# A change to a kernel

A Trainium2 kernel in raw Bass. Each change is traced through the code before it is run; then its result is given, and at the end why.

## The inputs

From the reference program:

~~~python
kernel_name = 'mk_seq_postln_d1_jaxref_r4_feef26'
_drawn_inputs = setup_inputs
def setup_inputs(seed: int=0):
    np.random.seed(seed)
    _w = jnp.asarray
    def _L0_attn_setup():
        import jax, jax.numpy as jnp
        import numpy as np
        B, N, C = (8, 1024, 256)
        key = jax.random.key(seed)
        k1, k2, k3 = jax.random.split(key, 3)
        x = jax.random.normal(k1, (B, N, C), dtype=jnp.float32)
        w_qkv = jax.random.normal(k2, (3 * C, C), dtype=jnp.float32) * C ** (-0.5)
        w_conv1 = jax.random.normal(k3, (C,), dtype=jnp.float32) * C ** (-0.5)
        return {'x': x, 'w_qkv': w_qkv, 'w_conv1': w_conv1}
    _L0_attn_in = _L0_attn_setup()
    def _L0_ffn_setup():
        import jax, jax.numpy as jnp
        import numpy as np
        D = 256
        H = 192
        E = 8
        K = 2
        NS = 2
        ROUTE_SCALE = 1.0
        def _gated_mlp(x, w1, w2):
            h = x @ w1.T
            y, g = jnp.split(h, 2, axis=-1)
            return y * jax.nn.silu(g) @ w2.T
        key = jax.random.key(seed)
        ks = jax.random.split(key, 6)
        s = 0.02
        return {'x': jax.random.normal(ks[0], (2, 256, D), jnp.float32), 'gate_w': jax.random.normal(ks[1], (E, D), jnp.float32) * s, 'W1': jax.random.normal(ks[2], (E, 2 * H, D), jnp.float32) * s, 'W2': jax.random.normal(ks[3], (E, D, H), jnp.float32) * s, 'Ws1': jax.random.normal(ks[4], (2 * NS * H, D), jnp.float32) * s, 'Ws2': jax.random.normal(ks[5], (D, NS * H), jnp.float32) * s}
    _L0_ffn_in = _L0_ffn_setup()
    _d = {'L0_attn_x': _L0_attn_in['x'], 'L0_attn_w_qkv': _L0_attn_in['w_qkv'], 'L0_attn_w_conv1': _L0_attn_in['w_conv1'], 'L0_ffn_gate_w': _L0_ffn_in['gate_w'], 'L0_ffn_W1': _L0_ffn_in['W1'], 'L0_ffn_W2': _L0_ffn_in['W2'], 'L0_ffn_Ws1': _L0_ffn_in['Ws1'], 'L0_ffn_Ws2': _L0_ffn_in['Ws2']}
    _x0 = _d['L0_attn_x']
    _d['L0_attn_x'] = jax.random.normal(jax.random.fold_in(jax.random.key(seed), 1), (2, 2048, 256), dtype=_x0.dtype)
    del _x0
    return _d
def setup_inputs(seed=0):
    import zlib
    import numpy as np
    out = dict(_drawn_inputs(seed))
    spreads = {}
    factors = {'L0_ffn_gate_w': 8.0,
     'L0_ffn_W1': 8.0,
     'L0_ffn_W2': 8.0,
     'L0_ffn_Ws1': 2.875,
     'L0_ffn_Ws2': 2.794}
    for name, (base, spread) in spreads.items():
        noise = np.random.default_rng([zlib.crc32(name.encode()), seed]).standard_normal(out[name].shape)
        drawn = base * np.exp(spread * noise) if base else spread * noise
        out[name] = jnp.asarray(drawn.astype(out[name].dtype))
    for name, factor in factors.items():
        out[name] = (out[name] * factor).astype(out[name].dtype)
    return out
~~~

## The kernel

This version passes the check below. Parts that the changes do not touch are left out, as marked.

~~~python
from contextlib import ExitStack
import numpy as np
import concourse.bass as bass
import concourse.mybir as mybir
F32 = mybir.dt.float32
F32R = mybir.dt.float32r
I32 = mybir.dt.int32
BF16 = mybir.dt.bfloat16
ALU = mybir.AluOpType
ACT = mybir.ActivationFunctionType
AX = mybir.AxisListType
RMAX = bass.bass_isa.ReduceOp.max
RADD = bass.bass_isa.ReduceOp.add
P = 128
B, N, C = 2, 2048, 256
TB = N // P
NT = B * TB
KC = C // P
E, K, H = 8, 2, 192
F = 2 * H
HS = 384
MC = HS // P
G = 4
GT = G * P
NG = NT // G
# ... lines 26 to 35 left out
CX = C + 2 + E
# ... lines 37 to 39 left out
RING = 1536
# ... lines 41 to 45 left out
LAST = NG - 1
# ... lines 47 to 60 left out
def post_norm_layer(nc, x, w_qkv, w_kv_t, w_conv, gate_t, w1_t, w2_t, ws1_t, ws2_t, out):
    rows_in = nc.dram_tensor("rows_in", [ROWS, CX], F32, kind="Internal").ap()
    rows_out = nc.dram_tensor("rows_out", [OUTS, C], F32, kind="Internal").ap()
    with ExitStack() as ctx:
        def sb(name, shape, dt=F32):
            return ctx.enter_context(nc.sbuf_tensor(name, shape, dt))
        def sem(name):
            return ctx.enter_context(nc.semaphore(name))
        def pair(name):
            return [sem(f"{name}_even"), sem(f"{name}_odd")]
        xs = sb("xs", [P, NT, C])
# ... lines 72 to 74 left out
        ws1hi, ws1lo = (sb(f"ws1{n}", [P, KC, 2 * HS], F32R) for n in ("hi", "lo"))
        ws2hi, ws2lo = (sb(f"ws2{n}", [P, MC, C], F32R) for n in ("hi", "lo"))
        x2 = [sb(f"x2_{n}", [P, G, CX]) for n in range(2)]
        xthi, xtlo = (sb(f"xt{n}", [P, KC, GT], F32R) for n in ("hi", "lo"))
        hthi, htlo = (sb(f"ht{n}", [P, MC, GT], F32R) for n in ("hi", "lo"))
        with nc.sbuf_tensor("bx", [P, 4, GT], F32R) as bx:
# ... lines 81 to 91 left out
        lv = sb("lv", [P, B, TB])
        att = sb("att", [P, C])
        small = sb("small", [P, B, 8])
        bst = sb("bst", [P, G, 6])
        mv = sb("mv", [P, NT, 2])
        rstd = sb("rstd", [P, NT])
        minus = sb("minus", [P, NT])
        row0 = sb("row0", [P, C])
        junk = sb("junk", [P, 2, C])
        sums1 = sb("sums1", [P, C])
        rowsum = sb("rowsum", [P, NT])
        nmean = sb("nmean", [P, NT])
        square = sb("square", [P, NT])
# ... lines 105 to 110 left out
        row = sb("row", [P, 4])
# ... lines 112 to 154 left out
        bank = ctx.enter_context(nc.psum_tensor("bank", [P, 8, 512], F32))
        banks = [bank[:, n] for n in range(8)]
        wq = mix[:, 0, :].rearrange("p (k c) -> p k c", k=KC)
        wv = mix[:, 1, :].rearrange("p (k c) -> p k c", k=KC)
        wkt = mix[:, 2, :].rearrange("p (k c) -> p k c", k=KC)
        sg = [mix[:, n, :] for n in range(2)]
        prod = [mix[:, 2 + n, :] for n in range(2)]
        first = x2[0][:, 0, 0:C]
        wide = [x2[n][:, 1, 0:C] for n in range(B)]
        tall = [x2[0][:, 2, 0:C], junk[:, 0, :]]
        grow = [mix[:, 0, n * C:(n + 1) * C] for n in range(B)]
        tri = sums1[:, 0:P]
        prow = [mix[:, 3, 0:C], sums1[:]]
# ... lines 168 to 175 left out
        padded = work[:, 3 * RING:3 * RING + B * TB * 32].rearrange("p (b t m) -> p b t m", b=B, m=32)
        wvt = work[:, 3 * RING + B * TB * 32:4 * RING].rearrange("p (k c) -> p k c", k=KC)
        agent = padded[:, :, :, 0]
# ... lines 179 to 185 left out
        def last_results(n, k):
            return x2[k][:, 2 * n:2 * n + 2, 0:C] if n < 2 else spare_rows[n - 2][:, k]
        tokf = tok[:].rearrange("p b t -> p (b t)")
        bank_x, bank_h = banks[0:2], [bank[:, 2 + 2 * n:4 + 2 * n] for n in range(2)]
        bank_t, bank_y = banks[6][:, 0:3 * P].rearrange("p (q t) -> p q t", t=P), banks[7]
        s_x = [sem(f"x_loaded{n}") for n in range(NG)]
# ... lines 192 to 205 stand in the diff
        s_lg, s_m = sem("logits"), sem("chosen")
        s_pos, s_slot, s_sc = sem("positions"), sem("slots"), pair("scattered")
        s_lsum, s_top8, s_idx, s_sel, s_place, s_tmp = (
            sem(f"route_{n}") for n in ("logits", "top8", "index", "masks", "places", "terms"))
# ... lines 210 to 239 left out
        DVE = ["g_row", "g", "max", "rcp", "col", "lmax", "mrow", "neg", "prcp", "s_row", "s"]
# ... lines 241 to 243 left out
            return 1 + DVE.index(name)
        def pe_at(name):
            return 1 + PE.index(name)
        def act_at(name):
# ... lines 248 to 256 stand in the diff
        NEWTONS = [(0, 2 * G), (2 * G, 4 * G), (4 * G, 5 * G), (5 * G, 6 * G), (6 * G, 7 * G), (7 * G, NT)]
        MEASURED = {19: (0, 0), 20: (0, 1), 21: (1, 0), 22: (1, 1), 24: (2, 0), 25: (2, 1), 27: (3, 0), 28: (3, 1),
                    31: (4, 0), 32: (4, 1), 36: (5, 0)}
        SCALED = {24: 0, 30: 1, 34: 2}
        FINISHED = {25: (0, 0), 26: (0, 1), 27: (1, 0), 28: (1, 1), 31: (2, 0), 32: (2, 1), 33: (3, 0), 34: (3, 1),
                    35: (4, 0), 36: (4, 1)}
        STATS = [(q, h) for q in range(NG) for h in range(2)]
        def newton_of(t):
# ... lines 265 to 270 stand in the diff
            return banks[3][:, at + k * size:at + (k + 1) * size]
        def hidden(g, m):
            return MC * g + m
# ... lines 274 to 290 left out
            parts, free = bank_t.ap[0], bank_t.ap[-1][0]
            return bass.AP(bank_t.tensor, bank_t.offset, [list(parts), [P * free, used], [P * free, 2], [free, P]])
        def pairs(step):
# ... lines 294 to 300 stand in the diff
        LO = parts(ws1lo, ws2lo, w1lo, w2lo, w2rlo)
        PIECES = len(HI)
        DMAS = [1, 1, 2, 2, 2, 2, 1, 1, 2, 2]
        RAW = [ring[n % 3][:, 0:HI[n].shape[1]] for n in range(PIECES)]
        @block.sync
        def _(sp):
            def load_x(q):
                b, t = q * G // TB, q * G % TB
                sp.dma_start(xs[:, q * G:(q + 1) * G, :],
                             x[b].rearrange("(p j) c -> p j c", j=TB)[:, t:t + G, :]).then_inc(s_x[q], 16)
            def room_for(n):
                if n >= 3:
                    sp.wait_ge(s_wlo, n - 2)
            sp.dma_start(wq, w_qkv[0:C].rearrange("(k p) c -> p k c", p=P)).then_inc(s_wq, 16)
            sp.dma_start(wcol[:], w_conv).then_inc(s_wq, 16)
            for q in range(NP):
                load_x(q)
            sp.dma_start(wkt, w_kv_t[:, 0:C].rearrange("(k p) c -> p k c", p=P)).then_inc(s_wk, 16)
# ... lines 319 to 329 stand in the diff
                for e in range(2):
                    sp.dma_start(RAW[2 + n].rearrange("p (e k f) -> p e k f", e=2, k=KC)[:, e],
                                 w1_t[2 * n + e].rearrange("(k p) f -> p k f", p=P)).then_inc(s_raw[2 + n], 16)
            for n in range(2):
                room_for(6 + n)
                sp.dma_start(RAW[6 + n].rearrange("p (e c) -> p e c", e=4),
                             w2_t[4 * n:4 * n + 4, 0:P].rearrange("e p c -> p e c")).then_inc(s_raw[6 + n], 16)
            for n in range(2):
                room_for(8 + n)
                for h in range(2):
                    sp.dma_start(RAW[8 + n][h * HR:(h + 1) * HR].rearrange("p (e c) -> p e c", e=4),
                                 w2_t[4 * n:4 * n + 4, P:H].rearrange("e p c -> p e c")).then_inc(s_raw[8 + n], 16)
            sp.wait_ge(s_mem, 2)
            for n in range(IDLE):
                sp.dma_start(rows_in[E * CAP + n * P:E * CAP + (n + 1) * P, :], clear[:]).then_inc(s_pad, 16)
            def row_of(b):
                return sp.value_load(brow[0:1, b:b + 1], min_val=0, max_val=ROWS - P)
            def rows_of(j):
                return [row_of(b) for b in range(2 * j, 2 * j + width(j))]
            def load_rows(j, rows):
                if j >= 4:
                    sp.wait_ge(s_bxp, j - 3)
                    sp.wait_ge(s_to, (j - 4) // 2 + 1)
                for b, r in enumerate(rows):
                    sp.dma_start(xq[j // 2 % 2][:, (2 * j + b) % 4], rows_in[bass.ds(r, P), :]).then_inc(s_ld[j % 4], 16)
            sp.wait_ge(s_wlo, PIECES)
            for n in range(2):
                sp.wait_ge(s_sc[n], 16 * K * G * ((FULL_AFTER + 1 - n) // 2))
            sp.wait_ge(s_tbl, 1)
# ... lines 359 to 362 left out
            sp.wait_ge(s_ends, 1)
            for j in range(4, FULL // 2):
                for e in pads.get(j, ()):
                    r = sp.value_load(zrow[0:1, e:e + 1], min_val=0, max_val=ROWS - P)
                    sp.dma_start(rows_in[bass.ds(r, P), :], clear[:]).then_inc(s_pad, 16)
                load_rows(j, known[j - 4])
            sp.wait_ge(s_tbl, 2)
            rows = rows_of(FULL // 2)
            for n in range(2):
                sp.wait_ge(s_sc[n], 16 * K * G * NP)
            sp.wait_ge(s_pad, 16 * (IDLE + E))
# ... lines 374 to 378 left out
            def load_last(n, closed):
                at = TB - 2 * G + 2 * n
                for m in range(4):
                    sp.wait_ge(s_st[m], stored(m, closed))
                for k in range(K):
                    sp.dma_start(last_results(n, k), results[k, B - 1][:, at:at + 2]).then_inc(s_last_in[n][k], 16)
            def store(t, tiles):
                b, j = t // TB, t % TB
                sp.dma_start(out[b].rearrange("(p j) c -> p j c", j=TB)[:, j:j + tiles, :],
                             xs[:, t:t + tiles, :]).then_inc(s_out, 16)
            def store_groups(groups):
                for q in groups:
                    sp.wait_ge(s_fin, 2 * q + 2)
                    store(q * G, G)
            store_groups(range(4))
            for u in range(2):
                sp.wait_ge(s_zev[u], LAST)
            sp.wait_ge(s_keep, 1)
# ... lines 397 to 402 left out
            sp.wait_ge(s_fin, 2 * NG - 1)
            sp.wait_ge(s_last, 1)
            store(NT - G, 2)
            sp.wait_ge(s_last, 2)
            store(NT - 2, 2)
            sp.wait_ge(s_out, 16 * (NG + 1))
        @block.gpsimd
        def _(pool):
# ... lines 411 to 429 stand in the diff
            pool.iota(eota[:], [[1, E]], base=0, channel_multiplier=0, allow_small_or_imprecise_dtypes=True)
            pool.iota(eblock[:], [[CAP // P, E]], base=0, channel_multiplier=0, allow_small_or_imprecise_dtypes=True)
            pool.iota(jcol[:], [[0, 1]], base=0, channel_multiplier=1, allow_small_or_imprecise_dtypes=True)
            pool.iota(token[:], [[N, B], [1, TB]], base=0, channel_multiplier=TB,
# ... lines 434 to 437 left out
            pool.iota(spare[:], [[P, NBK]], base=DUMMY, channel_multiplier=1,
                      allow_small_or_imprecise_dtypes=True).then_inc(s_set, 1)
            pool.wait_ge(s_set, 1)
            pool.tensor_scalar(above[:], ebase[:], -1.0 / P, 0.5 - 0.5 / P, ALU.mult, ALU.add)
            pool.tensor_scalar(under[:], ebase[:], -1.0 / P, 0.5 / P - 0.5, ALU.mult, ALU.add).then_inc(s_set, 1)
            def low(n):
                pool.wait_ge(s_whi, n + 1)
                size = HI[n].shape[1]
                width = size if n < 6 else 2 * P
                for at in (slice(c, c + width) for c in range(0, size, width)):
                    ins = pool.tensor_tensor(LO[n][:, at], RAW[n][:, at], HI[n][:, at].bitcast(F32), ALU.subtract)
                ins.then_inc(s_wlo, 1)
            def token_shift(b):
                pool.wait_ge(s_dot, dot_at("agent", b, TB - 1))
                pool.tensor_tensor(tok2[:, b, :], agent[:, b, :], agent[:, b, :], ALU.subtract).then_inc(s_tsh, 1)
            def token_softmax(b):
                pool.wait_ge(s_trc, b + 1)
# ... lines 455 to 479 stand in the diff
                for t in range(G):
                    if t == 2 and 0 < q < NG - 2:
                        rough_rstd(q + 2)
                    for k in range(K):
                        pool.indirect_dma_start(
                            rows_in[0:E * CAP, :], bass.IndirectOffsetOnAxis(slot[:, q * G + t, k:k + 1], 0),
                            x2[q % 2][:, t, :], None).then_inc(s_sc[q % 2], 16)
                if q == 0:
                    rough_rstd(2)
                elif q < 5:
                    low(5 + q)
            results = rows_out[0:DUMMY].rearrange("(k b p j) c -> k b p j c", k=K, b=B, p=P)
            def add_results(q, k):
                if k:
                    pool.wait_ge(s_got[q], 16)
                pool.dma_start(xs[:, q * G:(q + 1) * G, :], results[k, q * G // TB][:, q * G % TB:q * G % TB + G],
                               accum_op=ALU.add).then_inc(s_got[q], 16)
            def rough_rstd2(n):
# ... lines 498 to 500 left out
                pool.tensor_scalar(ln2[0][:, tiles], mv[:, tiles, 1], EPS, None, ALU.add).then_inc(s_vare, 1)
# ... lines 502 to 506 left out
            def scale_and_shift(n):
                tiles, done = slice(*NEWTONS[n]), 5 * (n - HIDDEN)
                mean, var = mv[:, tiles, 0], ln2[0][:, tiles]
# ... lines 510 to 547 left out
        def _(act):
            def high(n):
                act.wait_ge(s_raw[n], 16 * DMAS[n])
                act.activation(HI[n], RAW[n], ACT.Copy).then_inc(s_whi, 1)
            def token_exp(b):
                act.wait_ge(s_tsh, b + 1)
                act.activation(tok[:, b, :], tok2[:, b, :], ACT.Exp).then_inc(s_tex, 1)
            def channel_exp(b):
                act.wait_ge(s_dve[b], dve("max"))
                if b:
                    act.wait_ge(s_pe[0], pe_at("col"))
                act.activation(att[:], banks[4][:, 0:C], ACT.Exp, bias=small[:, b, 0:1],
                               accum_out=small[:, b, 1:2]).then_inc(s_act[b], 1)
            def value_exp(b):
                act.wait_ge(s_dve[b], dve("neg"))
                act.activation(agent[:, b, :], lv[:, b, :], ACT.Exp, bias=small[:, b, 5:6],
                               accum_out=small[:, b, 6:7]).then_inc(s_act[b], 1)
            def statistics(g, parts=1):
                size = G // parts
                for part in range(parts):
                    tiles = slice(g * G + part * size, g * G + (part + 1) * size)
                    act.wait_ge(s_add, tiles.stop)
# ... lines 570 to 593 stand in the diff
                    act.wait_ge(s_sc[g % 2], 16 * K * G * (g // 2))
                    act.wait_ge(s_zev[1], g - 1)
                for t in range(G):
                    tile = g * G + t
                    ins = act.activation(x2[g % 2][:, t, 0:C], xs[:, tile, :], ACT.Identity,
                                         bias=minus[:, tile:tile + 1], scale=rstd[:, tile:tile + 1])
                ins.then_inc(s_x2, 1)
            def rows_hi(g):
                for k in range(KC):
                    act.wait_ge(s_xtp, KC * g + k + 1)
                    act.activation(xthi[:, k, :], banks[k][:], ACT.Copy).then_inc(s_xhi, 1)
# ... lines 605 to 607 left out
            def hidden_hi(g, m):
                act.wait_ge(s_pr, hidden(g, m) + 1)
                act.activation(hthi[:, chunk(g, m), :], prod[buf(g, m)], ACT.Copy).then_inc(s_hhi, 1)
            def block_hi(j):
                act.wait_ge(s_bxp, j + 1)
                act.activation(bxhi[j % 2][:, 0:C * width(j)], bank_x[j % 2][:, 0:C * width(j)], ACT.Copy).then_inc(s_bxhi, 1)
            act.wait_ge(s_rs, 2)
            for t in range(2):
# ... lines 616 to 628 stand in the diff
                if g != 1:
                    normalise(g + 1)
                hidden_hi(g, 1)
# ... lines 632 to 637 stand in the diff
                    value_exp(1)
# ... lines 639 to 645 stand in the diff
            block_hi(1)
            act.wait_ge(s_x2, LAST)
            act.activation(xs[:, LAST * G:NT, :], x2[LAST % 2][:, :, 0:C], ACT.Copy).then_inc(s_keep, 1)
            def finish_tiles(tiles):
# ... lines 650 to 654 left out
                for t in tiles:
                    ins = act.activation(xs[:, t, :], xs[:, t, :], ACT.Identity, bias=ln2[4][:, t:t + 1],
# ... lines 657 to 660 left out
            def step(i, at):
# ... lines 662 to 666 left out
                if (j := at(-1)) is not None:
                    act.wait_ge(s_bhp, j + 1)
                    act.activation(bhhi[j % 2].rearrange("p (b k) t -> p b k t", b=2)[:, 0:width(j)],
                                   both_sides(width(j)), ACT.Copy).then_inc(s_bhhi, 1)
                if (j := at(0)) is not None and j % 2 == 0:
# ... lines 672 to 674 left out
                    act.activation(exps[:, 0], tanh[:], ACT.Copy, scale=-1.0, bias=1.0).then_inc(s_soft[0], 1)
                if (j := at(-2)) is not None:
# ... lines 677 to 681 left out
                    for b in range(width(j)):
# ... lines 683 to 685 left out
                        ins = act.activation(by[j % 4][:, b * C:(b + 1) * C], result(j, b), ACT.Copy,
# ... lines 687 to 694 left out
            def deviations(n):
                first, last = NEWTONS[n]
                act.wait_ge(s_var, max(stat_at(t // G, t % G // 2) for t in range(first, last)))
                act.activation(ln2[0][:, first:last], mv[:, first:last, 1], ACT.Sqrt, bias=epst[:], scale=0.25).then_inc(s_std, 1)
# ... lines 699 to 710 left out
            act.activation(ln2[4][:, NT - G:NT - G + 1], mv[:, NT - G, 0:1], ACT.Copy, scale=-1.0).then_inc(s_centre, 1)
            act.wait_ge(s_centre, 1)
            act.activation(xs[:, NT - G, :], xs[:, NT - G, :], ACT.Identity,
# ... lines 714 to 716 left out
            act.activation(xs[:, NT - G, :], xs[:, NT - G, :], ACT.Copy, scale=ln2[3][:, NT - G:NT - G + 1]).then_inc(s_fin, 1)
        @block.tensor
        def _(pe):
            pe.wait_ge(s_wq, 32)
            pe.wait_ge(s_a, 1)
# ... lines 722 to 728 stand in the diff
                        pe.wait_ge(s_dot, dot_at(kind, b, t))
                    q = slice(t % 4 * 32, t % 4 * 32 + 32)
                    mm = pe.matmul(bank[q, 0:C], padded[:, b, t, :], xs[:, b * TB + t, :], start=(t < 4),
                                   stop=(t >= TB - 4))
                return mm
            def rows_to_columns(at, rows):
                for k in range(KC):
                    mm = pe.matmul(at[:, k * P:(k + 1) * P], rows[:, k * P:(k + 1) * P], ones[:], start=True, stop=True)
                return mm
            def with_matrix(row, spread, matrix):
                for k in range(KC):
                    mm = pe.matmul(row, spread[:, k * P:(k + 1) * P], matrix[:, k, :], start=(k == 0), stop=(k == KC - 1))
                return mm
            def channel_logits(b):
                pe.wait_ge(s_dve[b], dve("g_row"))
                rows_to_columns(banks[3][:, 0:C], grow[b]).then_inc(s_pe[b], 1)
                pe.wait_ge(s_dve[b], dve("g"))
                pe.wait_ge(s_wk, 16)
                with_matrix(banks[4][:, 0:C], wide[b], wkt).then_inc(s_pe[b], 1)
            def token_column(b):
                pe.wait_ge(s_act[b], act_at("exp"))
                for k in range(KC):
                    mm = pe.matmul(banks[3][:, k * P:(k + 1) * P], att[0:1, k * P:(k + 1) * P], ones[0:1, :],
                                   start=True, stop=True)
                mm.then_inc(s_pe[b], 1)
            def token_row(b):
                pe.wait_ge(s_dve[b], dve("col"))
                pe.wait_ge(s_wv, 16)
                with_matrix(token_bank[b][:, 0:C], wide[b], wv).then_inc(s_pe[b], 1)
            def token_maxima(b):
                pe.wait_ge(s_dve[b], dve("lmax"))
                pe.matmul(max_bank[b][0:1, C:C + P], small[:, b, 2:3], ident[:], start=True, stop=True).then_inc(s_pe[b], 1)
            def token_max(b):
                pe.wait_ge(s_dve[b], dve("mrow"))
                pe.matmul(max_bank[b][:, C + P:C + P + 2], ones[0:1, :], small[0:1, b, 3:4].broadcast_to([1, 2]), start=True,
                          stop=True).then_inc(s_pe[b], 1)
            def token_sums(b):
                pe.wait_ge(s_act[b], act_at("p"))
                weighted_sum(sum_bank[b], b, range(TB))
                pe.matmul(sum_bank[b][:, 2 * C - 2:2 * C], ones[:], small[:, b, 6:7].broadcast_to([P, 2]), start=True,
                          stop=True).then_inc(s_pe[b], 1)
            def spread_token_sums(b, at):
                pe.wait_ge(s_dve[b], dve("s_row"))
                rows_to_columns(at, prow[b]).then_inc(s_pe[b], 1)
            def value(b, at):
                pe.wait_ge(s_dve[b], dve("s"))
                pe.wait_ge(s_wvt, 16)
                with_matrix(at, tall[b], wvt).then_inc(s_pe[b], 1)
            def warm(n, bank):
                for _ in range(n):
                    pe.matmul(bank[:, 0:P], onesb[:], onesb[:], start=True, stop=True)
            weighted_sum(banks[1], 0, range(TB), "agent").then_inc(s_pe[0], 1)
# ... lines 781 to 783 left out
            weighted_sum(banks[2], 1, range(0, EARLY), "agent")
            pe.wait_ge(s_set, 1)
            warm(54, banks[1])
            token_maxima(0)
            warm(6, banks[1])
            token_max(0)
            warm(10, banks[1])
            token_sums(0)
            weighted_sum(banks[2], 1, range(EARLY, EARLY + 3), "agent")
            spread_token_sums(0, banks[3][:, 0:C])
            weighted_sum(banks[2], 1, range(EARLY + 3, TB), "agent").then_inc(s_pe[1], 1)
            value(0, banks[6][:, 0:C])
            warm(24, banks[1])
# ... lines 797 to 811 stand in the diff
                for k in range(KC):
                    for t in range(G):
                        mm = pe.transpose(banks[k][:, t * P:(t + 1) * P], x2[g % 2][:, t, k * P:(k + 1) * P], ident[:])
                    mm.then_inc(s_xtp, 1)
            def logits_of(g):
                if g:
                    pe.wait_ge(s_slot, g)
                pe.wait_ge(s_xt, g + 1)
                if g == LAST:
                    pe.wait_ge(s_zev[1], g)
                for t in range(G):
                    steps = [(xt, k) for xt in (xthi, xtlo) for k in range(KC)]
                    for a, (xt, k) in enumerate(steps):
                        mm = pe.matmul(route_bank(g)[:, t * 2 * E:(t + 1) * 2 * E], xt[:, k, t * P:(t + 1) * P],
                                       gate[:, k].rearrange("p h e -> p (h e)"),
                                       start=(a == 0), stop=(a == len(steps) - 1))
                mm.then_inc(s_lg, 1)
            def first_layer(g, m, parts=(0, 1)):
# ... lines 830 to 842 stand in the diff
                    mm.then_inc(s_h, 1)
            def places(g):
                pe.wait_ge(s_m, g + 1)
                at = route_bank(g)[:, 64:64 + (G + 1) * E]
                pe.matmul(at, trib[:], chosen[:], start=True, stop=False)
                for d in range(1, G + 1):
                    mm = pe.matmul(at[:, d * E:], onesb[:], chosen[:, 0:(G + 1 - d) * E], start=False, stop=(d == G))
                if g == NG - 1:
                    for t in range(2):
                        mm = pe.matmul(route_bank(g)[:, 64 + (G + 1) * E:64 + (G + 2) * E], onesb[:],
                                       chosen[:, t * E:(t + 1) * E], start=(t == 0), stop=(t == 1))
                mm.then_inc(s_pos, 1)
            def second_layer(g, t, order):
                bank = shared_bank(g, t // 2)
                for n in order:
                    m = chunk(g, n)
                    steps = [(hthi, ws2hi), (htlo, ws2hi), (hthi, ws2lo)]
                    for a, (ht, w) in enumerate(steps):
                        mm = pe.matmul(bank[:, (t % 2) * C:(t % 2 + 1) * C], ht[:, m, t * P:(t + 1) * P],
                                       w[:, m, :], start=(t % 2 == 0 and n == 0 and a == 0),
                                       stop=(n == MC - 1 and a == len(steps) - 1), skip_group_check=True)
                return mm
            def spread_table(n):
                pe.wait_ge(s_entry, n + 1)
                for k in range(2):
                    mm = pe.matmul(spread(n, k), entry[:, k:k + 1].broadcast_to([P, P]), ident[:, SPANS[n]], start=True,
# ... lines 869 to 876 stand in the diff
                places(g)
                if g == FULL_AFTER + 1:
                    spread_table(0)
                first_layer(g, 2)
# ... lines 881 to 905 left out
            def block_transposes(j):
                pe.wait_ge(s_ld[j % 4], loaded(j))
                for b in range(width(j)):
                    for k in range(KC):
                        mm = pe.transpose(bank_x[j % 2][:, (2 * b + k) * P:(2 * b + k + 1) * P],
# ... lines 911 to 919 stand in the diff
            block_transposes(0)
            block_transposes(1)
# ... lines 922 to 925 left out
            def step(i, at):
                if (j := at(1)) is not None and j > 1:
                    block_transposes(j)
                if (j := at(0)) is not None:
# ... lines 930 to 939 left out
                    steps = [(bx, w, k) for bx, w in ((bxhi, w1hi), (bxlo, w1hi), (bxhi, w1lo)) for k in range(KC)]
                    for b in range(width(j)):
                        e = ids[2 * j + b]
                        for a, (bx, w, k) in enumerate(steps):
                            mm = pe.matmul(bank_h[j % 2][:, b, 0:F], bx[j % 2][:, (2 * b + k) * P:(2 * b + k + 1) * P],
                                           w[:, bass.ds(e, 1), k, :], start=(a == 0), stop=(a == len(steps) - 1))
                    mm.then_inc(s_bh, 1)
                    if j == 0:
                        places(LAST)
                if (j := at(-1)) is not None:
                    if j == PAIRS - 1:
                        pe.wait_ge(s_bpr, j)
                        first_layer(LAST, 0, [0])
# ... lines 953 to 959 left out
                if (j := at(-2)) is not None:
                    if j == PAIRS - 1:
                        first_layer(LAST, 0, [1])
# ... lines 963 to 971 left out
                    for b in range(width(j)):
                        e = ids.pop(2 * j + b)
                        first, second = bhhi[j % 2][:, 3 * b, :], bhhi[j % 2][:, 1 + b, :]
                        steps = [(first, w2hi), (bhlo[j % 2][:, b, :], w2hi), (first, w2lo), (second, w2rhi),
                                 (second, w2rlo)]
                        for a, (ht, w) in enumerate(steps):
                            mm = pe.matmul(result(j, b), ht, w[:, bass.ds(e, 1), :],
                                           start=(a == 0), stop=(a == len(steps) - 1))
                        if j >= BY_BLOCK:
                            mm.then_inc(s_by, 1)
                    if j < BY_BLOCK:
                        mm.then_inc(s_by, 1)
# ... lines 984 to 988 left out
            for n in range(MC):
                pe.wait_ge(s_ht, hidden(LAST, n) + 1)
                for t in range(G):
                    mm = second_layer(LAST, t, [n])
                    if n == MC - 1 and t % 2:
                        mm.then_inc(s_z[t // 2], 1)
        @block.vector
        def _(vec):
            vec.wait_ge(s_wq, 32)
            vec.wait_ge(s_mem, 1)
            for k in range(KC):
                ins = vec.tensor_scalar(first[:, k * P:(k + 1) * P], ones[:], wcol[:, k:k + 1], None, ALU.mult)
            ins.then_inc(s_a, 1)
            def dots(row, dst, kind, b, tiles):
                for t in tiles:
                    tile = b * TB + t
                    vec.wait_ge(s_x[tile // G], 16)
                    nth = dot_at(kind, b, t)
                    if nth > 2:
                        vec.wait_ge(s_dot, nth - 2)
                    vec.tensor_tensor_reduce(junk[:, nth % 2, :], xs[:, tile, :], row, 1.0, 0.0, ALU.mult, ALU.add,
                                             dst[:, b, t:t + 1]).then_inc(s_dot, 1)
            def agents(b, tiles):
                dots(banks[0][:, 0:C], agent, "agent", b, tiles)
            def token_logits(b, tiles):
                vec.wait_ge(s_pe[b], pe_at("r"))
                dots(token_bank[b][:, 0:C], lv, "logit", b, tiles)
            def sums_row(b):
                vec.wait_ge(s_pe[b], pe_at("g"))
                vec.tensor_scalar(grow[b], banks[1 + b][:, 0:C], SCALE, None, ALU.mult).then_inc(s_dve[b], 1)
            def sums_spread(b):
                vec.wait_ge(s_pe[b], pe_at("g_spread"))
                vec.tensor_copy(wide[b], banks[3][:, 0:C]).then_inc(s_dve[b], 1)
            def channel_max(b):
                vec.wait_ge(s_pe[b], pe_at("logits"))
                vec.tensor_reduce(small[:, b, 0:1], banks[4][:, 0:C], AX.X, ALU.max, negate=True).then_inc(s_dve[b], 1)
            def channel_sum(b):
                vec.wait_ge(s_act[b], act_at("exp"))
                vec.reciprocal(small[:, b, 1:2], small[:, b, 1:2]).then_inc(s_dve[b], 1)
            def channel_spread(b):
                vec.wait_ge(s_pe[b], pe_at("col"))
# ... lines 1030 to 1036 stand in the diff
                vec.tensor_reduce(small[0:1, b, 3:4], max_bank[b][0:1, C:C + P], AX.X, ALU.max,
                                  negate=True).then_inc(s_dve[b], 1)
            def token_shift(b):
                vec.wait_ge(s_pe[b], pe_at("lmax_b"))
                vec.tensor_copy(small[:, b, 5:6], max_bank[b][:, C + P:C + P + 1]).then_inc(s_dve[b], 1)
            def value_row(b):
                vec.wait_ge(s_pe[b], pe_at("psum"))
                vec.reciprocal(small[:, b, 7:8], sum_bank[b][:, 2 * C - 1:2 * C]).then_inc(s_dve[b], 1)
                vec.tensor_copy(prow[b], sum_bank[b][:, 0:C]).then_inc(s_dve[b], 1)
            def value_spread(b, src):
                vec.wait_ge(s_pe[b], pe_at("s_spread"))
# ... lines 1048 to 1052 left out
            def add_attention(tile, row):
                vec.scalar_tensor_tensor(xs[:, tile, :], row, tokf[:, tile:tile + 1], xs[:, tile, :], ALU.mult,
                                         ALU.add, rowsum[:, tile:tile + 1]).then_inc(s_add, 1)
# ... lines 1056 to 1066 left out
                vec.tensor_tensor(minus[:, tiles], nmean[:, tiles], rstd[:, tiles], ALU.mult).then_inc(s_rs, 1)
            def layer_norm(g, part):
                row = banks[6][:, 0:C] if g < 2 else row0[:] if g < NP else att[:]
# ... lines 1070 to 1080 stand in the diff
            token_reciprocal(0)
            agents(1, range(0, 4))
            channel_max(0)
            agents(1, range(4, 6))
            channel_sum(0)
# ... lines 1086 to 1092 stand in the diff
            agents(1, range(EARLY + 2, EARLY + 3))
            token_shift(0)
            agents(1, range(EARLY + 3, TB))
            value_row(0)
            value_spread(0, banks[3][:, 0:C])
# ... lines 1098 to 1116 stand in the diff
                    ins = vec.tensor_tensor(xtlo[:, k, :], banks[k][:], xthi[:, k, :].bitcast(F32), ALU.subtract)
                ins.then_inc(s_xt, 1)
            def route(g):
                row = x2[g % 2]
# ... lines 1121 to 1159 left out
            steps = [0]
            def table(ins):
                steps[0] += 1
                ins.then_inc(s_tb, 1)
                vec.wait_ge(s_tb, steps[0])
# ... lines 1165 to 1176 left out
            def rows_of(n):
                vec.wait_ge(s_table, n + 1)
                vec.tensor_scalar(brow[:, SPANS[n]], spread(n, 1)[0:1], float(P), None, ALU.mult).then_inc(s_tbl, 1)
# ... lines 1180 to 1187 left out
            def full_blocks():
                vec.wait_ge(s_slot, FULL_AFTER)
                vec.wait_ge(s_set, 2)
# ... lines 1191 to 1244 left out
            def tables(g):
                if g + 1 == FULL_AFTER:
                    vec.wait_ge(s_slot, g)
                    vec.wait_ge(s_set, 2)
# ... lines 1249 to 1330 left out
            def weights(q):
                low, exp = exps[:, 0], exps[:, 1]
                vec.wait_ge(s_soft[0], q + 1)
                vec.reciprocal(low, low).then_inc(s_soft[1], 1)
                vec.wait_ge(s_soft[1], q + 1)
                vec.scalar_tensor_tensor(exp, tanh[:], 1.0, low, ALU.add, ALU.mult).then_inc(s_soft[2], 1)
# ... lines 1337 to 1345 left out
            def step(i, at):
# ... lines 1347 to 1361 left out
                if (j := at(-1)) is not None:
                    high, used = bhhi[j % 2], width(j)
# ... lines 1364 to 1476 left out
~~~

## The check

Each version is built for the chip and then run in the instruction-level simulator with its race detector on. The run must end, and the outputs must be finite and agree with the reference within bounds. A version can fail by a data race, a semaphore race, a deadlock, NaN or inf, wrong values, a read of memory that it has not written, or a refusal by the build. The simulator fills memory that was never written with NaN and refuses most reads of bytes that still belong to an earlier tile.

## Change 1, to the kernel above

~~~diff
--- before.py
+++ after.py
@@ -192,14 +192,16 @@
         s_wq, s_wk, s_wv, s_wvt, s_gate = (sem(f"{n}_loaded") for n in ("wq", "wk", "wv", "wv_t", "gate"))
         s_raw = [sem(f"raw_loaded{n}") for n in range(10)]
         s_whi, s_wlo, s_ghi, s_glo = sem("weights_hi"), sem("weights_lo"), sem("gate_hi"), sem("gate_lo")
-        s_mem, s_zero, s_set = sem("cleared"), sem("padding_cleared"), sem("constants")
+        s_mem, s_set = sem("cleared"), sem("constants")
         s_pad = sem("padding_written")
-        s_a, s_apsum = sem("conv_spread"), sem("agent_row")
+        s_a = sem("conv_spread_and_agent_row")
         s_dve, s_pe, s_act = ([sem(f"att{b}_{n}") for b in range(B)] for n in ("vector", "tensor", "scalar"))
         s_dot = sem("token_dots")
+        s_term, s_dotsum = sem("token_terms"), sem("token_row_copied_and_terms_summed")
         s_tsh, s_tex, s_trc, s_tok = (sem(f"token_{n}") for n in ("shift", "exp", "reciprocal", "softmax"))
         s_add, s_nm, s_sq = sem("att_added"), sem("ln1_mean"), sem("ln1_squares")
-        s_row0, s_row1 = sem("value_row0"), sem("value_row1")
+        s_first_var = sem("first_variance")
+        s_row01 = sem("value_rows_kept")
         s_first = [sem(f"first_tiles_{n}") for n in ("scalar", "vector")]
         s_x2, s_xtp, s_xhi, s_xt = sem("x2"), sem("x2t_psum"), sem("x2t_hi"), sem("x2t")
         s_rs, s_vareps = sem("ln1_rstd"), sem("ln1_var_eps")
@@ -248,9 +250,12 @@
             return 1 + SCALAR.index(name)
         LN_AHEAD = 2
         EARLY = 10
+        ALONE = TB - 5
         DOTS = ([("agent", 0, t) for t in range(TB)] + [("agent", 1, t) for t in range(EARLY)]
-                + [("logit", 0, t) for t in range(TB)] + [("agent", 1, t) for t in range(EARLY, TB)]
+                + [("logit", 0, t) for t in range(ALONE)] + [("agent", 1, t) for t in range(EARLY, TB)]
                 + [("logit", 1, t) for t in range(TB)])
+        def squared(tiles):
+            return tiles - (tiles >= G)
         def dot_at(kind, b, t):
             return 1 + DOTS.index((kind, b, t))
         token_bank, max_bank, sum_bank = (banks[5], banks[3]), (banks[6], banks[3]), (banks[7], banks[3])
@@ -265,6 +270,8 @@
             return [n for n, (first, last) in enumerate(NEWTONS) if first <= t < last][0]
         def stat_at(q, h):
             return 1 + STATS.index((q, h))
+        krow = sums1[:]
+        terms = [x2[1][:, 0, 0:C], x2[1][:, 2, 0:C], x2[1][:, 3, 0:C], x2[0][:, 3, 0:C], row0[:]]
         SPANS = [slice(0, FULL), slice(FULL, NBK)]
         def spread(n, k):
             at, size = n * F, SPANS[n].stop - SPANS[n].start
@@ -294,7 +301,7 @@
             for j in range(PAIRS + 2):
                 step(j, lambda d, j=j: j + d if 0 <= j + d < PAIRS else None)
         def parts(s1, s2, a, b, r):
-            return ([s1[:].rearrange("p k f -> p (k f)"), s2[:].rearrange("p m c -> p (m c)")]
+            return ([s2[:].rearrange("p m c -> p (m c)"), s1[:].rearrange("p k f -> p (k f)")]
                     + [a[:, 2 * n:2 * n + 2].rearrange("p e k f -> p (e k f)") for n in range(4)]
                     + [w[:, 4 * n:4 * n + 4].rearrange("p e c -> p (e c)") for w in (b, r) for n in range(2)])
         HI = parts(ws1hi, ws2hi, w1hi, w2hi, w2rhi)
@@ -319,11 +326,11 @@
             sp.dma_start(wv, w_qkv[2 * C:3 * C].rearrange("(k p) c -> p k c", p=P)).then_inc(s_wv, 16)
             for q in range(NP, NG):
                 load_x(q)
-            sp.dma_start(RAW[0].rearrange("p (k f) -> p k f", k=KC),
-                         ws1_t.rearrange("(k p) f -> p k f", p=P)).then_inc(s_raw[0], 16)
+            sp.dma_start(RAW[0].rearrange("p (m c) -> p m c", m=MC),
+                         ws2_t.rearrange("(m p) c -> p m c", p=P)).then_inc(s_raw[0], 16)
             sp.dma_start(gatef[:], gate_t.rearrange("(k p) e -> p k e", p=P)).then_inc(s_gate, 16)
-            sp.dma_start(RAW[1].rearrange("p (m c) -> p m c", m=MC),
-                         ws2_t.rearrange("(m p) c -> p m c", p=P)).then_inc(s_raw[1], 16)
+            sp.dma_start(RAW[1].rearrange("p (k f) -> p k f", k=KC),
+                         ws1_t.rearrange("(k p) f -> p k f", p=P)).then_inc(s_raw[1], 16)
             sp.dma_start(wvt, w_kv_t[:, C:2 * C].rearrange("(k p) c -> p k c", p=P)).then_inc(s_wvt, 16)
             for n in range(4):
                 room_for(2 + n)
@@ -411,19 +418,19 @@
             pool.memset(ones[:], 1.0).then_inc(s_mem, 1)
             pool.memset(ident[:], 0.0)
             pool.memset(epst[:], EPS / 4)
-            pool.memset(padded, 0.0).then_inc(s_zero, 1)
+            pool.memset(padded, 0.0).then_inc(s_mem, 1)
             pool.memset(chosen[:], 0.0)
             pool.memset(onesb[:], 1.0)
             pool.memset(half[:], -0.5)
             pool.memset(tri, 1.0)
             pool.memset(clear[:, 0:C], 0.0)
             pool.memset(clear[:, C:CX], float(OUTS)).then_inc(s_mem, 1)
-            pool.wait_ge(s_mem, 2)
+            pool.wait_ge(s_mem, 3)
             pool.affine_select(out=ident[:], in_=ident[:], compare_op=ALU.not_equal, fill=1.0, base=0,
                                pattern=[[-1, P]], channel_multiplier=1)
             pool.affine_select(out=tri, in_=tri, compare_op=ALU.is_gt, fill=0.0, base=0,
                                pattern=[[1, P]], channel_multiplier=-1).then_inc(s_mem, 1)
-            pool.wait_ge(s_mem, 3)
+            pool.wait_ge(s_mem, 4)
             pool.tensor_copy(trib[:], tri)
             pool.iota(begin[:], [[CAP, E]], base=0, channel_multiplier=0, allow_small_or_imprecise_dtypes=True)
             pool.iota(ebase[:], [[CAP, E]], base=0, channel_multiplier=0, allow_small_or_imprecise_dtypes=True)
@@ -455,25 +462,31 @@
                 pool.tensor_tensor(tok[:, b, :], tok[:, b, :], tok2[:, b, :], ALU.mult).then_inc(s_tok, 1)
             def rough_rstd(g):
                 tiles = slice(g * G, (g + 1) * G)
-                pool.wait_ge(s_sq, (g + 1) * G)
+                pool.wait_ge(s_sq, squared((g + 1) * G))
+                if g == 0:
+                    pool.wait_ge(s_first_var, 3)
                 pool.tensor_scalar(vareps[:, tiles], square[:, tiles], 1.0 / C, EPS, ALU.mult, ALU.add).then_inc(s_vareps, 1)
                 pool.wait_ge(s_vareps, g + 1)
                 pool.tensor_tensor(rough[:, tiles], vareps[:, tiles], half[:, 0:G], ALU.pow).then_inc(s_newton[0], 1)
             token_shift(0)
             token_softmax(0)
-            low(0)
+            pool.wait_ge(s_dotsum, 1)
+            for n, t in enumerate(range(ALONE, TB)):
+                pool.wait_ge(s_x[t // G], 16)
+                pool.tensor_tensor(terms[n], xs[:, t, :], krow, ALU.mult).then_inc(s_term, 1)
             pool.wait_ge(s_ghi, 1)
             pool.tensor_tensor(gate[:, :, 1, :], gatef[:], gate[:, :, 0, :].bitcast(F32), ALU.subtract).then_inc(s_glo, 1)
+            low(0)
+            token_shift(1)
             low(1)
             low(2)
-            token_shift(1)
+            rough_rstd(0)
             low(3)
-            low(4)
-            rough_rstd(0)
             pool.wait_ge(s_first[1], 2)
             token_softmax(1)
+            low(4)
+            rough_rstd(1)
             low(5)
-            rough_rstd(1)
             pool.wait_ge(s_rs, 4)
             for q in range(NG):
                 pool.wait_ge(s_slot, q + 1)
@@ -570,24 +583,29 @@
                     act.activation(nmean[:, tiles], rowsum[:, tiles], ACT.Copy, scale=-1.0 / C).then_inc(s_nm, 1)
                     act.wait_ge(s_nm, part + 1 if g == 0 else g + 2)
                     for t in range(tiles.start, tiles.stop):
+                        if t == G - 1:
+                            continue
                         if t >= 2:
-                            act.wait_ge(s_sq, t - 1)
+                            act.wait_ge(s_sq, squared(t) - 1)
                         act.activation(squares[:, t % 2], xs[:, t, :], ACT.Square, bias=nmean[:, t:t + 1],
                                        accum_out=square[:, t:t + 1]).then_inc(s_sq, 1)
             token_exp(0)
             channel_exp(0)
-            high(0)
+            act.wait_ge(s_pe[0], pe_at("r"))
+            act.activation(krow, token_bank[0][:, 0:C], ACT.Copy).then_inc(s_dotsum, 1)
+            for n, t in enumerate(range(ALONE, TB)):
+                act.wait_ge(s_term, n + 1)
+                act.activation(terms[n], terms[n], ACT.Identity, accum_out=lv[:, 0, t:t + 1]).then_inc(s_dotsum, 1)
             act.wait_ge(s_gate, 16)
             act.activation(gate[:, :, 0, :], gatef[:], ACT.Copy).then_inc(s_ghi, 1)
+            high(0)
+            value_exp(0)
             high(1)
             high(2)
-            value_exp(0)
+            token_exp(1)
             high(3)
-            token_exp(1)
-            high(4)
             statistics(0, 2)
             channel_exp(1)
-            high(5)
             def normalise(g):
                 act.wait_ge(s_rs, 2 * g + 2)
                 if g >= 2:
@@ -616,13 +634,12 @@
                 act.activation(x2[0][:, t, 0:C], xs[:, t, :], ACT.Identity, bias=minus[:, t:t + 1],
                                scale=rstd[:, t:t + 1]).then_inc(s_first[0], 1)
             rows_hi(0)
-            high(6)
+            high(4)
             statistics(1)
-            high(7)
             act.preload_act_table(ACT.Silu)
             for g in range(LAST):
-                if 2 <= g <= 3:
-                    high(6 + g)
+                if 1 <= g <= 4:
+                    high(5 + g)
                 silu(g, 0)
                 hidden_hi(g, 0)
                 silu(g, 1)
@@ -632,6 +649,8 @@
                 if g == 1:
                     normalise(2)
                 silu(g, 2)
+                if g == 0:
+                    high(5)
                 hidden_hi(g, 2)
                 rows_hi(g + 1)
                 if g == 0:
@@ -639,7 +658,7 @@
                     act.preload_act_table(ACT.Silu)
                 if g == 1:
                     act.wait_ge(s_pe[1], pe_at("value"))
-                    act.activation(att[:], banks[3][:, 0:C], ACT.Copy).then_inc(s_row1, 1)
+                    act.activation(att[:], banks[3][:, 0:C], ACT.Copy).then_inc(s_row01, 1)
                 if g + LN_AHEAD < NG:
                     statistics(g + LN_AHEAD)
             block_hi(0)
@@ -722,7 +741,7 @@
             for k in range(KC):
                 mm = pe.matmul(banks[0][:, 0:C], first[:, k * P:(k + 1) * P], wq[:, k, :],
                                start=(k == 0), stop=(k == KC - 1))
-            mm.then_inc(s_apsum, 1)
+            mm.then_inc(s_a, 1)
             def weighted_sum(bank, b, tiles, kind=None):
                 for t in tiles:
                     if kind:
@@ -797,15 +816,14 @@
             channel_logits(1)
             warm(16, banks[1])
             token_column(1)
-            warm(20, banks[1])
             pe.wait_ge(s_glo, 1)
             pe.wait_ge(s_wlo, 2)
             def first_transposes():
-                for t in range(G):
+                for t in (0, 2, 3, 1):
                     pe.wait_ge(s_first[t // 2], t % 2 + 1)
                     for k in range(KC):
                         mm = pe.transpose(banks[k][:, t * P:(t + 1) * P], x2[0][:, t, k * P:(k + 1) * P], ident[:])
-                        if t == G - 1:
+                        if t == 1:
                             mm.then_inc(s_xtp, 1)
             def transposes(g):
                 pe.wait_ge(s_x2, g)
@@ -830,13 +848,19 @@
                 if g < LAST and hidden(g, m) >= 2:
                     pe.wait_ge(s_pr, hidden(g, m) - 1)
                 if g == 0 and m == 1:
-                    pe.wait_ge(s_row0, 1)
+                    pe.wait_ge(s_row01, 1)
                 for h in parts:
                     o, bank = h * HS + chunk(g, m) * P, hidden_banks(g, m)[h]
                     if m == 0 and 0 < g < LAST:
                         pe.wait_ge(s_zev[h], g)
-                    steps = [(w, xt, k) for w, xt in ((ws1hi, xthi), (ws1hi, xtlo), (ws1lo, xthi)) for k in range(KC)]
+                    terms = ((ws1hi, xthi), (ws1hi, xtlo), (ws1lo, xthi))
+                    if g == m == h == 0:
+                        pe.wait_ge(s_xhi, KC)
+                        terms = ((ws1hi, xthi), (ws1lo, xthi), (ws1hi, xtlo))
+                    steps = [(w, xt, k) for w, xt in terms for k in range(KC)]
                     for a, (w, xt, k) in enumerate(steps):
+                        if g == m == h == 0 and a == 2 * KC:
+                            pe.wait_ge(s_xt, 1)
                         mm = pe.matmul(bank[:], w[:, k, o:o + P], xt[:, k, :],
                                        start=(a == 0), stop=(a == len(steps) - 1))
                 if 1 in parts:
@@ -869,8 +893,10 @@
                                    stop=True, skip_group_check=True)
                 mm.then_inc(s_table, 1)
             def group(g):
+                if g == 0:
+                    first_layer(g, 0, [0])
                 logits_of(g)
-                first_layer(g, 0)
+                first_layer(g, 0, [1] if g == 0 else (0, 1))
                 if g == 1:
                     token_sums(1)
                 first_layer(g, 1)
@@ -911,9 +937,7 @@
                                           xq[j // 2 % 2][:, (2 * j + b) % 4, k * P:(k + 1) * P], ident[:])
                 mm.then_inc(s_bxp, 1)
             first_transposes()
-            warm(8, banks[4])
             token_row(1)
-            warm(12, banks[4])
             for g in range(LAST):
                 group(g)
             pe.wait_ge(s_xt, NG)
@@ -1030,7 +1054,11 @@
                 vec.wait_ge(s_dve[b], dve("rcp"))
                 vec.tensor_scalar(wide[b], banks[3][:, 0:C], small[:, b, 1:2], None, ALU.mult).then_inc(s_dve[b], 1)
             def lane_max(b):
-                vec.wait_ge(s_dot, dot_at("logit", b, TB - 1))
+                if b:
+                    vec.wait_ge(s_dot, dot_at("logit", 1, TB - 1))
+                else:
+                    vec.wait_ge(s_dot, dot_at("logit", 0, ALONE - 1))
+                    vec.wait_ge(s_dotsum, 1 + TB - ALONE)
                 vec.tensor_reduce(small[:, b, 2:3], lv[:, b, :], AX.X, ALU.max).then_inc(s_dve[b], 1)
             def token_max(b):
                 vec.wait_ge(s_pe[b], pe_at("lmax_t"))
@@ -1070,11 +1098,18 @@
                 if g % NP == 0 and part[0] == 0:
                     vec.wait_ge(s_tok, g // NP + 1)
                 if g == NP and part[0] == 0:
-                    vec.wait_ge(s_row1, 1)
+                    vec.wait_ge(s_row01, 2)
                 for t in part:
                     add_attention(g * G + t, row)
-            vec.wait_ge(s_zero, 1)
-            vec.wait_ge(s_apsum, 1)
+            def first_variance():
+                vec.wait_ge(s_add, G)
+                vec.bn_stats(bst[:, 0, :], xs[:, G - 1, :]).then_inc(s_first_var, 1)
+                vec.wait_ge(s_first_var, 1)
+                vec.bn_aggr(mv[:, G - 1, :], bst[:, 0, :]).then_inc(s_first_var, 1)
+                vec.wait_ge(s_first_var, 2)
+                vec.tensor_scalar(square[:, G - 1:G], mv[:, G - 1, 1:2], float(C), None, ALU.mult).then_inc(s_first_var, 1)
+            vec.wait_ge(s_mem, 2)
+            vec.wait_ge(s_a, 2)
             agents(0, range(TB))
             sums_row(0)
             sums_spread(0)
@@ -1086,7 +1121,7 @@
             agents(1, range(6, 7))
             channel_spread(0)
             agents(1, range(7, EARLY))
-            token_logits(0, range(TB))
+            token_logits(0, range(ALONE))
             lane_max(0)
             agents(1, range(EARLY, EARLY + 2))
             token_max(0)
@@ -1098,19 +1133,20 @@
             sums_row(1)
             vec.wait_ge(s_pe[0], pe_at("value"))
             layer_norm(0, range(G))
+            first_variance()
             sums_spread(1)
+            layer_norm(1, range(0, 2))
             channel_max(1)
-            layer_norm(1, range(0, 2))
-            channel_sum(1)
             inverse_std(0)
             vec.wait_ge(s_rs, 2)
             for t in range(2, G):
                 vec.tensor_scalar(x2[0][:, t, 0:C], xs[:, t, :], rstd[:, t:t + 1], minus[:, t:t + 1], ALU.mult,
                                   ALU.add).then_inc(s_first[1], 1)
+            channel_sum(1)
             channel_spread(1)
             token_reciprocal(1)
             layer_norm(1, range(2, G))
-            vec.tensor_copy(row0[:], banks[6][:, 0:C]).then_inc(s_row0, 1)
+            vec.tensor_copy(row0[:], banks[6][:, 0:C]).then_inc(s_row01, 1)
             def rows_lo(g):
                 for k in range(KC):
                     vec.wait_ge(s_xhi, KC * g + k + 1)
~~~

### Trace

1. Hunks in order.
- Semaphores: `s_zero` folds into `s_mem`, `s_apsum` into `s_a`, `s_row0`/`s_row1` into `s_row01`. `s_term`, `s_dotsum`, `s_first_var` are new.
- `ALONE = 11`: five batch-0 logits leave `DOTS`. `squared` skips tile 3.
- `krow` is `sums1`. `terms` are x2[1] slots 0, 2, 3, x2[0] slot 3 and `row0`.
- Pieces 0 and 1 swap (ws2, ws1), with their DMAs.
- Pool: `s_mem` counts, five products, new `low` order.
- Scalar: copy of bank 5 to `krow`, five accumulations, tile 3 skipped, `high` moved.
- Tensor: warm-ups dropped, transposes reordered, `first_layer(0, 0)` split around `logits_of(0)`.
- Vector: `lane_max`, `first_variance`, moved calls.

2. `s_mem` is now 1 after `ones`, 2 after `padded`, 3 after `clear`, 4 after `tri`. Does every old wait still mean the same? Vector's wait for 1 still means `ones`, and its wait for 2 replaces `s_zero`. Sync still has `sp.wait_ge(s_mem, 2)` before it reads `clear[:]`, and 2 no longer covers `clear`. Earlier on that queue, however, `room_for(9)` waits for `s_wlo` 7. That comes from `low(6)` on Pool, long after `pool.wait_ge(s_mem, 3)`. So `clear` is finished through that chain. Tensor uses `ident` after `pe.wait_ge(s_set, 1)`, which lies past Pool's wait for 4. Waits on `s_mem` in unshown lines cannot be judged.

3. Shared counters. `s_a`: Vector gives 1, Tensor waits for 1 before its matmul gives 2, Vector waits for 2, so the order is fixed. `s_row01`: could Scalar's copy meet Tensor's wait for 1? That copy waits for `value` of batch 1. Tensor issues it after `token_sums(1)` in group 1, past `first_layer(0, 1)`, which holds the wait. Vector's copy is therefore first. `s_dotsum` has Scalar increments only (1, then 2 to 6), `s_term` Pool only, `s_first_var` Vector only.

4. Bytes of `krow`. `tri` lives in `sums1`. Its reader `pool.tensor_copy(trib[:], tri)` precedes Pool's wait on `s_set` 1, and `s_tsh` follows; Scalar's `token_exp(0)` waits for `s_tsh`. `prow[1]`, also `sums1`, is written in `value_row(1)`. That is long after Vector waited for `s_dotsum` 6, which implies all five Pool reads.

5. Bytes of `terms`. `wide` uses slot 1 of both x2 buffers, `first` x2[0] slot 0, `tall[0]` x2[0] slot 2, so there is no overlap. Product n: Pool waits for `s_x[t // G]` (2 for t = 11, 3 for 12 to 15), multiplies, gives `s_term` n+1. Scalar waits for it and rewrites in place with `accum_out=lv[:, 0, t:t + 1]`. x2[0] slot 3 and `row0` are rewritten by Vector after `lane_max(0)`, whose wait is `1 + TB - ALONE` = 6. x2[1] is rewritten by Scalar itself in `normalise(1)`. Columns 0 to 10 of `lv` come from Vector, 11 to 15 from Scalar, and all precede the reduction. The xs tiles 11 to 15 change in `layer_norm`, again later. Pool touches SBUF only.

6. Bank 5. Scalar's `act.activation(krow, token_bank[0][:, 0:C], ACT.Copy)` and Vector's `token_logits(0, ...)` both wait only for `r`. Are these two reads ordered? No printed line orders them. The Trainium skill's PSUM page says two engines on one bank and quadrant at the same moment collide on silicon, reads against reads included. For data, neither read changes bytes, and the writer, `token_row(0)`, is waited for by both. Vector first runs `agents(1, range(7, EARLY))`, three 256-column dots, after `channel_spread(0)`, while Tensor makes `r` and Scalar copies. That separation is likely but not enforced. Whether the simulator's detector counts two reads is not stated; this remains the one open place.

7. `squared`. Square increments: tiles 0, 1, 2, 4, 5, 6, 7 give 1 to 7. Tile 2 waits for squared(2)-1 = 1. Tile 4 waits for 3-1 = 2, though its scratch half was last used by tile 2, increment 3. Is that a gap? Scalar has already passed `act.wait_ge(s_rs, 2)`, which depends on `rough_rstd(0)`, and that waits for `squared(4)` = 3. Tile 2 is therefore done. Tile 5 waits for 3 and its half was last used by tile 1 (2). Tile 6 waits for 4 (tile 4). Tile 8 waits for 6 (tile 6).

8. `first_variance`. It waits for `s_add` 4, then bn_stats over 256 columns, bn_aggr and a scale by C, each behind its own count. `square[:, 3]` becomes C times variance, the same quantity as the squared deviations summed. Pool waits for 3 before reading. `nmean` of tile 3 is still made by Scalar, since only the Square is skipped.

9. Pieces. HI[0] is 3·256 = 768 wide and HI[1] is 2·768 = 1536 = RING, so both fit their ring slots. Both are one DMA, as `DMAS` says. Tensor waits for `s_wlo` 2, so either order covers both. What else aliases the ring tail is unshown.

10. Deadlock walk. Pool: products, gate, low 0, shift 1, low 1, 2, rough 0, low 3, softmax 1, low 4, rough 1, low 5. Scalar: sums, gate, high 0, value_exp 0, high 1, 2, token_exp 1, high 3, statistics 0, channel_exp 1, first tiles, rows_hi, high 4, statistics 1.
- token_exp 1 needs shift 1, which of the low pieces needs only low 0.
- high 3 needs `s_wlo` 1 for its load.
- rough 0 needs statistics 0 and `first_variance`, both without low 3.
- Softmax 1 needs Vector's reciprocal after `channel_spread(1)`, which needs `token_column(1)`, issued before the transposes.
- low 4 needs high 4, after `rows_hi(0)`; the transposes wait for `s_glo` 1, `s_wlo` 2 and `s_first`, none of which needs low 4.
- rough 1 precedes low 5, and high 5 follows silu(0, 2), so `normalise(1)` is served first.
- For q = 1 to 4, low(5+q) meets high(5+g) at g = q. Scatters precede each low, so `normalise` can advance. high 9 needs `s_wlo` 7, given at q = 1.
No cycle appears.

11. Split first layer. The transposes run 0, 2, 3, 1 and `s_xtp` rises on tile 1, the last, once per k. Part 0 waits for `s_xhi` 2, uses ws1hi·xthi and ws1lo·xthi (four matmuls), then waits for `s_xt` 1 at a = 4 = 2·KC, before xtlo. All six terms are present. `s_h` rises only with part 1. Could its bank still be read, now that it starts before `s_xt`? `s_xhi` implies that Scalar finished `channel_exp(1)` and the bank 5 copy. Tile 3's transpose implies that Vector passed `channel_max(1)`, and `token_row(1)` implies `channel_spread(1)`. Of banks 4 to 7, only bank 6 is still being read (by `layer_norm(1, range(2, G))` and for `row0`), and the guard for it stands at m = 1; the definition of `hidden_banks` is left out.

12. Weighing. No printed line gives an unordered write, a cycle, a wrong term or an illegal operand. The riskiest new access is the reuse of x2 and `row0` as product space and of `sums1` for the copied row, closed by `vec.wait_ge(s_dotsum, 1 + TB - ALONE)`. The remaining doubt is the pair of unordered reads of bank 5, which would show as a bank conflict if reads are counted. The forecast is a pass, with that conflict as the chief alternative.

Verdict before the run: it passes the check (chance of passing: 70 in 100).

### Result

The version failed with a data race.

~~~text
PsumBankConflict: PSUM bank conflict (core 0): DVE READ(bank) and the earlier Activation READ(bank) both use PSUM bank 5, partitions 0-31, and nothing orders them: the earlier instruction is Activation instruction #3 and engine DVE is only synchronized with Activation instructions through #2.
Prior Instruction I-2019 : ACT Activation wait:S[att0_tensor]>=5 out=[dt.float32@sums1_set:[[256, 128], [1, 256]]] in=[dt.float32@bank_set+2560:[[4096, 128], [1, 256]], 0, 1, 0] func=ActivationFunctionType.Copy  update:S[token_row_copied_and_terms_summed]++1
Current Instruction I-7786 : DVE TENSOR_TENSOR_REDUCE wait:S[token_dots]>=25 out=[dt.float32@junk_set+256:[[512, 128], [1, 256]], dt.float32@lv_set:[[32, 128], [1, 1]]] in=[dt.float32@xs_set:[[8192, 128], [1, 256]], dt.float32@bank_set+2560:[[4096, 128], [1, 256]], 0, 1] isa_opcode=174 verify=True op_name=TENSOR_TENSOR_REDUCE rd1_en=True subdim=0 shape=CustomDveShape.TTSS imm2=0.0 row=1 perf_max=0 stateful=False 
~~~

## Trying a fix

Step 6 found this fault. Activation I-2019, instruction #3, is the copy to `krow` (`sums1`) and raises `s_dotsum`; DVE I-7786, waiting for `token_dots` 25, is the first batch-0 logit dot, index 27. DVE knows Activation only through #2, so it needs `s_dotsum` 1.

~~~diff
--- before.py
+++ after.py
@@ -1037,4 +1037,6 @@
             def token_logits(b, tiles):
                 vec.wait_ge(s_pe[b], pe_at("r"))
+                if b == 0:
+                    vec.wait_ge(s_dotsum, 1)
                 dots(token_bank[b][:, 0:C], lv, "logit", b, tiles)
             def sums_row(b):
~~~

Vector starts its bank 5 dots only after the copy has finished. The copy needs `r`, `channel_exp(0)` and the batch-0 token shift, none of which waits for these dots, so no cycle forms. Counts 2 to 6 of `s_dotsum` follow count 1 on Scalar, so the wait stays sound. What remains is a second fault hidden behind this stop, perhaps in the early first layer or a left-out part. Chance of passing: 80 in 100.

The patched version passed the check.

The run confirms that `vec.wait_ge(s_dotsum, 1)` for batch 0 removes the conflict and that no second fault stops the check; the patched version was not run on a chip. The patch cures the fault and keeps the whole change. It gives up only the overlap of Vector's first logit dots with Scalar's copy. The same wait could stand just before the call `token_logits(0, range(ALONE))`. No run tested the other hunks alone.

## Why change 1 failed

A wait on the writer orders each reader after the writer, not the readers against each other. The check demands an order between two engines on one PSUM bank and quadrant, reads included. The Trainium skill's PSUM page gives the ground: Scalar-read with Vector-read on one bank and quadrant raised `PSUM_COLLISION` and mostly returned wrong data. Before the change, Scalar's copy did not exist, and on the printed lines only Vector's dots read the `r` result in bank 5.

On a chip the two reads collide if they overlap in time; no chip run is shown here.

The trace in hindsight. Step 6 found the pair and wrote "No printed line orders them", then left it with "Whether the simulator's detector counts two reads is not stated" and "That separation is likely but not enforced". Step 12 turned that into a pass. Likely timing orders nothing: `agents(1, range(7, EARLY))` waits for x loads and earlier dots, never for Scalar's copy, and Vector's first wait on `s_dotsum` stood in `lane_max(0)`, after the logits. "For data, neither read changes bytes" is false comfort, since the page cited in the same step reports colliding readers getting wrong data.

Step 5's split of `lv`, columns 0 to 10 from Vector and 11 to 15 from Scalar, holds on the printed lines.

To carry over. When a change gives a PSUM bank a reader on a second engine, look for a wait, or a chain of waits, that puts one reader's accesses after the other's; a shared wait on the writer does not order the two readers against each other, and Scalar and Vector reads of one bank and quadrant collide if they overlap.
